# A change to a kernel

A Trainium2 kernel in raw Bass. Each change is traced through the code before it is run; then its result is given, and at the end why.

## The inputs

From the reference program:

~~~python
kernel_name = 'mk_prb_d1_jaxref_r8_6b6292'
~~~

The reference program's inputs, by name, type and shape:

~~~text
L0_attn_x: float32 [1, 1024, 256]
L0_attn_Wq: float32 [256, 2048]
L0_attn_Wk: float32 [256, 2048]
L0_attn_Wv: float32 [256, 2048]
L0_attn_Wproj: float32 [2048, 256]
L0_attn_q_rms_w: float32 [128]
L0_attn_k_rms_w: float32 [128]
L0_attn_subln_w: float32 [128]
L0_ffn_weight: float8_e4m3fn [256, 256]
L0_ffn_weight_scale: float32 []
L0_ffn_input_scale: bfloat16 []
~~~

## The kernel

This version passes the check below. Parts that the changes do not touch are left out, as marked.

~~~python
import numpy as np
import concourse.bass as bass
from concourse import mybir
from contextlib import ExitStack
def build_block(nc, x, wq, wk, wv, wproj, q_w, k_w, sub_w, ffn_w, ffn_ws, ffn_xs, out):
    f32, f32r, bf16 = mybir.dt.float32, mybir.dt.float32r, mybir.dt.bfloat16
    i32, u8 = mybir.dt.int32, mybir.dt.uint8
    ALU, ACT, AX = mybir.AluOpType, mybir.ActivationFunctionType, mybir.AxisListType
    P = 128
    T, C = x.shape[0], x.shape[1]
    D = q_w.shape[0]
    H = wq.shape[1] // D
    NT = T // P
    KT = C // P
    NPAIR = NT // 2
    EPS = 1e-5
    SCALE = float(D) ** -0.5
    BIG = 1e30
    E4M3_MAX = 448.0
    ORDER = [7, 0, 6, 1, 5, 2, 4, 3]
    GROUPS = [sorted(ORDER[:4], reverse=True), sorted(ORDER[4:], reverse=True)]
    RANK = {i: (g, GROUPS[g].index(i)) for g in range(2) for i in GROUPS[g]}
    CHUNKS = [[(j, min(j + 4, i + 1)) for j in range(0, i + 1, 4)] for i in ORDER]
    CHUNK0 = [sum(len(c) for c in CHUNKS[:s]) for s in range(NT + 1)]
    CPH = CHUNK0[NT]
    MISC = ["ss0", "proj0a", "proj0b", "qkT0", "ss1", "qkT1", "qkT2", "qkT3", "proj1a", "proj1b"]
    JOB_BANK = {"ss0": "qkv", "proj0b": "yT", "ss1": "yT", "qkT2": "qkv", "proj1a": "qkv"}
    TAIL_BANK = {"ss0": "qkv", "proj0a": "small", "proj0b": None, "ss1": "big0", "proj1a": "qkv", "proj1b": "big1"}
    MISC_FIRST = [m for m in MISC if m.startswith("qkT")]
    MISC_LAST = [m for m in MISC if not m.startswith("qkT")]
    MISC_TAIL = ["ss0", "proj0a", "ss1", "proj0b", "proj1a", "proj1b"]
    def misc_done(h, job):
        if isinstance(h, int) and h < 0:
            return int(job[3]) + 1
        if isinstance(h, int) and h == 0:
            return NPAIR + MISC_FIRST.index(job) + 1
        base = NPAIR + len(MISC_FIRST) + (h - 1) * len(MISC)
        if isinstance(h, int) and h == H - 1:
            return base + MISC_LAST.index(job) + 1
        if isinstance(h, int) and h == H:
            return base - len(MISC) + len(MISC_LAST) + MISC_TAIL.index(job) + 1
        return base + MISC.index(job) + 1
    def past(eng, sem, count):
        if not isinstance(count, int) or count > 0:
            eng.wait_ge(sem, count)
    ctx = ExitStack()
    with ctx:
        def sb(name, shape, dt=f32):
            return ctx.enter_context(nc.sbuf_tensor(name, shape, dt))
        def pb(name, shape, dt=f32):
            return ctx.enter_context(nc.psum_tensor(name, shape, dt))
        def sem(name):
            return ctx.enter_context(nc.semaphore(name))
        ident = sb("ident", [P, P])
        ident_b = sb("ident_b", [P, P], bf16)
        ones = sb("ones", [P, 1])
# ... lines 57 to 59 left out
        acc = sb("acc", [P, NT, C])
# ... lines 61 to 81 left out
        neg_max = sb("neg_max", [P, 2, NT])
        row_sum = sb("row_sum", [P, 2, 2, 4])
        pT_hi = [sb(f"pT_hi{g}", [P, GROUPS[g][0] + 1, 4 * P], f32r) for g in range(2)]
        pT_lo = [sb(f"pT_lo{g}", [P, GROUPS[g][0] + 1, 4 * P], f32r) for g in range(2)]
        yT_hi = sb("yT_hi", [P, 2, 4 * P], f32r)
        yT_lo = sb("yT_lo", [P, 2, 4 * P], f32r)
        y_sq = sb("y_sq", [P, 2, 4 * P])
        y_ms = sb("y_ms", [P, 2, 4])
        y_el2 = sb("y_el2", [P, 2, 4])
        y_r = sb("y_r", [P, 2, 4])
        q_col = sb("q_col", [P, 4])
        stats = sb("stats", [P, NT, 6])
        mean_var = sb("mean_var", [P, NT, 2])
# ... lines 95 to 103 left out
        pT_ps = [pb(f"pT_ps{b}", [P, 512]) for b in range(2)]
        yT_ps = pb("yT_ps", [P, 512])
        qkv_ps = pb("qkv_ps", [P, 512])
        misc = pb("misc", [P, 512])
# ... lines 108 to 129 left out
        ffn_added = sem("ffn_added")
# ... lines 131 to 148 left out
        probs_ready = sem("probs_ready")
        pT_ready = sem("pT_ready")
        pT_hi_done = sem("pT_hi_done")
        pT_split = sem("pT_split")
        yT_ready = sem("yT_ready")
        y_hi_done = sem("y_hi_done")
        y_squared = sem("y_squared")
        y_split = sem("y_split")
        ss_ready = sem("ss_ready")
        el2_ready = sem("el2_ready")
        y_normed = sem("y_normed")
        proj_ready = sem("proj_ready")
        misc_read = sem("misc_read")
        stored = sem("stored")
        block = ctx.enter_context(nc.Block())
# ... lines 164 to 169 left out
        def over_heads(eng, body):
            body(0, 0, None)
            body(1, 1, 0)
            with eng.Fori(1, H // 2 - 1) as pair:
                body(pair * 2, 0, pair)
                body(pair * 2 + 1, 1, None)
            body(H - 2, 0, NT - 1)
            body(H - 1, 1, None)
        def scale_qk(eng, h, k):
            eng.tensor_tensor(
                qk_n[:, k % 2], stage_of(h, k)[:, :, 0:2 * D].rearrange("p t (a d) -> p t a d", d=D),
                qk_r[:, k % 2, :].rearrange("p (t a) -> p t a", a=2).unsqueeze(3).broadcast_to([P, 2, 2, D]),
                ALU.mult).then_inc(qk_normed, 1)
        w8T_ps = misc[:, :].bitcast(bf16)
        WARM_UP = 24
        def qkv_bank(h, k):
            return yT_ps if isinstance(h, int) and k % 2 and (h == 0 or h == 1 and k <= 5) else qkv_ps
        def xT_bank(n):
            return (pT_ps[0][:, :], pT_ps[1][:, :], misc[:, :], score_small[:, :])[n]
        def first_ps(k):
            return (misc[:, :], score_small[:, :], score_big[:, 0:4 * P], score_big[:, 4 * P:8 * P])[k]
        def stage_of(h, k):
            if isinstance(h, int) and h == 0 and k >= 2:
                room = bias[:, 1, :] if k == 2 else probs[:, 1, :]
                return room[:, 0:6 * D].rearrange("p (t n) -> p t n", t=2)
            return stage[:, k % 2]
        def squares_of(h, k):
            if isinstance(h, int) and h == 0 and k % 2:
                return y_sq[:, 0, :].rearrange("p (t n) -> p t n", t=2)
            return squares[:, :, :]
        def bank_of(h, job):
            if isinstance(h, int) and h == H:
                return TAIL_BANK[job]
            if is_last(h) and job == "ss1":
                return None
            return JOB_BANK.get(job)
        def job_ps(h, job):
            return {"yT": yT_ps[:, :], "qkv": qkv_ps[:, :], "small": score_small[:, :], "big0": score_big[:, 0:4 * P],
                    "big1": score_big[:, 4 * P:8 * P]}.get(bank_of(h, job), misc[:, :])
        def bias_xn(t):
            return bias[:, t // 4, (t % 4) * C:(t % 4 + 1) * C]
        def is_last(h):
            return isinstance(h, int) and h == H - 1
        def score_at(i):
            w = (i + 1) * P
            if i < 4:
                return score_small, 0, [(0, w)]
            if w == 640:
                return score_big, 128, [(0, 384), (384, 640)]
            return score_big, 0, [(0, 512), (512, w)]
        @block.sync
        def _(sp):
            for n in range(2):
                half = slice(n * NT // 2, (n + 1) * NT // 2)
                sp.dma_start(acc[:, half, :], x_v[:, half, :]).then_inc(x_loaded[n], 16)
            def load_w(h, par):
                for n, w in enumerate((wq_v, wk_v, wv_v)):
                    sp.dma_start(w_raw[:, par, :, n * D:(n + 1) * D], w[:, :, h, :]).then_inc(w_loaded[par], 16)
            def load_wp(h, par):
                sp.dma_start(wp_raw[:, par, :], wp_v[:, h, :]).then_inc(wp_loaded[par], 16)
            load_w(0, 0)
            load_w(1, 1)
            load_wp(0, 0)
            def head(h, par, tile):
                if not (isinstance(h, int) and h + 2 >= H):
                    sp.wait_ge(w_split, h + 1)
                    load_w(h + 2, par)
                if not is_last(h):
                    past(sp, wp_split, h)
                    load_wp(h + 1, 1 - par)
            over_heads(sp, head)
            for g in range(2):
                for n, i in enumerate(GROUPS[g]):
                    if n % 2 == 0:
                        sp.wait_ge(misc_read, misc_done(H, f"proj{g}{'ab'[n // 2]}"))
                    sp.dma_start(out_v[:, i, :], acc[:, i, :]).then_inc(stored, 16)
            sp.wait_ge(stored, 16 * NT)
        @block.gpsimd
        def _(pool):
            steps = [0]
            def link(ins):
                steps[0] += 1
                ins.then_inc(pool_step, 1)
                pool.wait_ge(pool_step, steps[0])
# ... lines 254 to 257 left out
            pool.wait_ge(const_ready, 1)
            pool.tensor_copy(ident_b[:, :], ident[:, :]).then_inc(const_ready, 1)
            pool.memset(ones[:, :], 1.0)
            for h in range(H):
                pool.memset(slopes[:, h:h + 1], float(np.float32(2.0 ** (-0.5 * (h + 1)))))
            for n in range(2):
                at = slice(n * NT // 2, (n + 1) * NT // 2)
                pool.wait_ge(var_ready, n + 1)
                pool.tensor_tensor(rstd[:, at], rstd[:, at], minus_half[:, at], ALU.pow).then_inc(rstd_ready, 1)
            link(pool.iota(dist[:, :], pattern=[[-1, T]], base=T - P, channel_multiplier=1,
                           allow_small_or_imprecise_dtypes=True))
            pool.affine_select(out=dist[:, :], in_=dist[:, :], compare_op=ALU.is_ge, fill=BIG, base=T - P,
                               pattern=[[-1, T]], channel_multiplier=1).then_inc(const_ready, 1)
            def split_w(h, par):
                pool.wait_ge(w_loaded[par], 48 * (h // 2 + 1) if isinstance(h, int) else (h - par) * 24 + 48)
                past(pool, qkv_ready, (h - 1) * NT)
                pool.nop(nofuse=True)
                pool.tensor_copy(w_hi[:, par], w_raw[:, par]).then_inc(w_hi_done, 1)
                pool.wait_ge(w_hi_done, h + 1)
                pool.tensor_tensor(w_lo[:, par], w_raw[:, par], w_hi[:, par].bitcast(f32),
                                   ALU.subtract).then_inc(w_split, 1)
            def split_wp(h, par):
                pool.wait_ge(wp_loaded[par], 16 * (h // 2 + 1) if isinstance(h, int) else (h - par) * 8 + 16)
                past(pool, proj_ready, (h - 1) * 4)
                pool.nop(nofuse=True)
                pool.tensor_scalar(wp_raw[:, par], wp_raw[:, par], q_col[:, 3:4], None,
                                   ALU.mult).then_inc(wp_scaled, 1)
                pool.wait_ge(wp_scaled, h + 1)
                pool.nop(nofuse=True)
                pool.tensor_copy(wp_hi[:, par], wp_raw[:, par]).then_inc(wp_hi_done, 1)
                pool.wait_ge(wp_hi_done, h + 1)
                pool.tensor_tensor(wp_lo[:, par], wp_raw[:, par], wp_hi[:, par].bitcast(f32),
                                   ALU.subtract).then_inc(wp_split, 1)
            def norm_qk(h, k):
                n = NPAIR * h + k
                pool.wait_ge(qk_meansq, n + 1)
                pool.tensor_tensor(qk_r[:, k % 2, :], qk_ms[:, k % 2, :], minus_half[:, 0:4],
                                   ALU.pow).then_inc(qk_r_ready, 1)
                if isinstance(h, int) and h == 0:
                    return
                pool.wait_ge(qk_r_ready, n + 1)
                past(pool, qkT_ready, n - 1)
                scale_qk(pool, h, k)
            def norm_y(h, g, now):
                pool.wait_ge(misc_read, misc_done(now, f"ss{g}"))
                pool.tensor_tensor(y_r[:, g, :], y_ms[:, g, :], minus_half[:, 0:4], ALU.pow).then_inc(y_normed, 1)
            pool.wait_ge(w_split, 1)
            split_w(1, 1)
            for k in range(NPAIR):
                norm_qk(0, k)
            pool.wait_ge(small_loaded, 80)
            def head(h, par, tile):
                first, last = isinstance(h, int) and h == 0, is_last(h)
                if not first:
# ... lines 312 to 327 left out
        def _(pe):
            def product(dst, a_hi, a_lo, b_hi, b_lo, start=True, stop=True):
                pe.matmul(dst, a_hi, b_hi, start=start, stop=False)
                pe.matmul(dst, a_hi, b_lo, start=False, stop=False)
                return pe.matmul(dst, a_lo, b_hi, start=False, stop=stop)
            def bank_free(h, job):
                if isinstance(h, int) and h < 0:
                    return
                tail = isinstance(h, int) and h == H
                jobs = MISC_TAIL if tail else MISC_LAST if is_last(h) else MISC
                if isinstance(h, int) and h == 0:
                    jobs = MISC_FIRST
                bank = bank_of(h, job)
                if tail and bank in ("small", "big0", "big1"):
                    pe.wait_ge(scores_masked, NT * H)
                    return
                if job == "ss0":
                    pe.wait_ge(qkv_read, min(NT * (h + 1) + 1, NT * H) if isinstance(h, int) else NT * h + NT + 1)
                    pe.wait_ge(misc_read, misc_done(h - 1, "qkT2" if isinstance(h, int) and h == 1 else "proj1a"))
                    return
                same = [m for m in jobs[:jobs.index(job)] if bank_of(h, m) == bank and (m != "ss0" or tail)]
                if same:
                    pe.wait_ge(misc_read, misc_done(h, same[-1]))
                elif bank == "qkv":
                    pe.wait_ge(qkv_read, NT * (min(h + 2, H) if isinstance(h, int) else h + 2))
                elif bank == "yT":
                    pe.wait_ge(y_split, 2 * h)
                else:
                    before = "qkT3" if isinstance(h, int) and h <= 1 else "proj1b"
                    pe.wait_ge(misc_read, misc_done(h - 1, before))
            def project(h, par, k):
                if k == 0:
                    pe.wait_ge(w_split, h + 1)
                past(pe, qkv_read, NT * h + k - (1 if isinstance(h, int) and (h == 0 or h == 1 and 1 <= k <= 6) else 0))
                if k == 0 and not (isinstance(h, int) and h <= 1):
                    pe.wait_ge(misc_read, misc_done(h - 2, "proj1a" if not (isinstance(h, int) and h == 2) else "qkT2"))
                if k == 1 and not (isinstance(h, int) and h <= 1):
                    pe.wait_ge(misc_read, misc_done(h - 1, "ss0"))
                for kt in range(KT):
                    at = (slice(None), kt, slice(k * P, (k + 1) * P))
                    last = product(qkv_bank(h, k)[:, 0:3 * D], xT_hi[at], xT_lo[at], w_hi[:, par, kt], w_lo[:, par, kt],
                                   start=kt == 0, stop=kt == KT - 1)
                last.then_inc(qkv_ready, 1)
            def transpose_qk(h, par, k, now):
                bank_free(now, f"qkT{k}")
                pe.wait_ge(qk_normed, NPAIR * h + k + 1)
                ps = first_ps(k) if isinstance(now, int) and now < 0 else job_ps(0, f"qkT{k}")
                for a in range(2):
                    for t in range(2):
                        last = pe.transpose(ps[:, (2 * a + t) * P:(2 * a + t + 1) * P],
                                            qk_n[:, k % 2, t, a, :], ident[:, :])
                last.then_inc(qkT_ready, 1)
            def score(h, par, s):
                i, n = ORDER[s], NT * h + s
                if s == 0:
                    pe.wait_ge(misc_read, misc_done(h - 1, "qkT3"))
                past(pe, scores_masked, n - 1)
                ps, at, parts = score_at(i)
                q = (slice(None), par, slice(i * P, (i + 1) * P))
                for a, b in parts:
                    last = product(ps[:, at + a:at + b], qT_hi[q], qT_lo[q], kT_hi[:, par, a:b], kT_lo[:, par, a:b])
                last.then_inc(scores_ready, 1)
            def transpose_probs(h, s):
                pe.wait_ge(probs_ready, NT * h + s + 1)
                for k, (a, b) in enumerate(CHUNKS[s]):
                    c = CPH * h + CHUNK0[s] + k
                    ps = pT_ps[(CHUNK0[s] + k) % 2]
                    past(pe, pT_split, c - 1)
                    for j in range(a, b):
                        last = pe.transpose(ps[:, (j - a) * P:(j - a + 1) * P],
                                            probs[:, s % 2, j * P:(j + 1) * P], ident[:, :])
                    last.then_inc(pT_ready, 1)
            def attend(h, par, g, half):
                nj = GROUPS[g][0] + 1
                weight = [sum(i >= j for i in GROUPS[g]) for j in range(nj)]
                cut = next(j for j in range(nj + 1) if 2 * sum(weight[:j]) >= sum(weight))
                if half == 0:
                    pe.wait_ge(pT_split, CPH * h + CHUNK0[4 * (g + 1)])
                    pe.wait_ge(v_split, NPAIR * (h + 1))
                    past(pe, y_split, 2 * h + g)
                    if g == 0 and not (isinstance(h, int) and h == 0):
                        pe.wait_ge(misc_read, misc_done(h, "ss1"))
                    elif g == 0:
                        pe.wait_ge(qkv_read, NT + 6)
                for j in range(0, cut) if half == 0 else range(cut, nj):
                    w = weight[j] * P
                    last = product(yT_ps[:, 0:w], v_hi[:, par, j, :], v_lo[:, par, j, :],
                                   pT_hi[g][:, j, 0:w], pT_lo[g][:, j, 0:w], start=j == 0, stop=j == nj - 1)
                if half == 1:
                    last.then_inc(yT_ready, 1)
            def sum_squares(h, g, now):
                bank_free(now, f"ss{g}")
                pe.wait_ge(y_squared, 2 * h + g + 1)
                for r in range(4):
                    last = pe.matmul(job_ps(h + 1, f"ss{g}")[:, r:r + 1], y_sq[:, g, r * P:(r + 1) * P], ones[:, 0:1],
                                     start=True, stop=True)
                last.then_inc(ss_ready, 1)
            def project_out(h, par, g, half, now):
                bank_free(now, f"proj{g}{'ab'[half]}")
                if isinstance(now, int) and now == 1 and (g, half) == (0, 0):
                    pe.wait_ge(w8T_read, 1)
                if half == 0:
                    pe.wait_ge(y_split, 2 * h + g + 1)
                    pe.wait_ge(wp_split, h + 1)
                for r in (2 * half, 2 * half + 1):
                    at = (slice(None), g, slice(r * P, (r + 1) * P))
                    last = product(job_ps(h + 1, f"proj{g}{'ab'[half]}")[:, (r % 2) * C:(r % 2 + 1) * C], yT_hi[at], yT_lo[at],
                                   wp_hi[:, par], wp_lo[:, par])
                last.then_inc(proj_ready, 1)
            pe.wait_ge(const_ready, 2)
            for _ in range(WARM_UP):
                pe.matmul(score_big[:, 0:4 * P], ident_b[:, :], ident_b[:, :].unsqueeze(1).broadcast_to([P, 4, P]),
                          start=True, stop=True)
            def transpose_x(n):
                half, kt = n // KT, n % KT
                pe.wait_ge(xn_ready, 4 * half + 4)
                for t in range(4):
                    last = pe.transpose(xT_bank(n)[:, t * P:(t + 1) * P],
                                        bias_xn(4 * half + t)[:, kt * P:(kt + 1) * P], ident[:, :])
                last.then_inc(xT_ready, 1)
            for n in range(2 * KT):
# ... lines 449 to 462 left out
            def transpose_w8():
                pe.wait_ge(wb_ready, 1)
                pe.wait_ge(misc_read, misc_done(0, "qkT3"))
                for o in range(KT):
                    for i in range(KT):
                        last = pe.transpose(w8T_ps[:, (i * KT + o) * P:(i * KT + o + 1) * P],
                                            wb[:, o, i * P:(i + 1) * P], ident_b[:, :])
                last.then_inc(w8T_ready, 1)
            def ffn(h, t):
                pe.wait_ge(xq_ready, t + 1)
                pe.wait_ge(y_split, 2 * h)
                for kt in range(KT):
                    last = pe.matmul(yT_ps[:, 0:C], xqT[:, kt, :], w8T[:, kt, :], start=kt == 0, stop=kt == KT - 1)
                last.then_inc(ffn_ready, 1)
            def head(h, par, tile):
                first, last = isinstance(h, int) and h == 0, is_last(h)
                for s in range(NT):
                    if s == 2 and not last and not first:
                        project(h + 1, 1 - par, 2)
                    if s < NT - 1:
                        score(h, par, s + 1)
                    elif not last:
                        score(h + 1, 1 - par, 0)
                    if s == 0:
                        if not last and not first:
                            project(h + 1, 1 - par, 0)
                        if not first:
                            attend(h - 1, 1 - par, 1, 0)
                            sum_squares(h - 1, 0, h)
                    if s == 1:
                        if not last and not first:
                            project(h + 1, 1 - par, 1)
                        if not first:
                            attend(h - 1, 1 - par, 1, 1)
                    if s == 3 and tile is not None:
                        ffn(h, tile)
                    if s in (2, 3, 4):
                        if not last and s > 2:
                            project(h + 1, 1 - par, 2 * s - 2)
                        if s == 4 and not first:
                            sum_squares(h - 1, 1, h)
                        elif not first:
                            if s == 3 and tile is not None:
                                pe.wait_ge(ffn_added, tile + 1)
                            project_out(h - 1, 1 - par, 0, s - 2, h)
                        if not last:
                            project(h + 1, 1 - par, 2 * s - 1)
# ... lines 510 to 515 left out
                    if s == 6:
                        if not last:
                            transpose_qk(h + 1, 1 - par, 3, h)
                        attend(h, par, 0, 1)
                        if not first:
                            project_out(h - 1, 1 - par, 1, 0, h)
                    if s == 7 and last:
                        project_out(h - 1, 1 - par, 1, 1, h)
                    transpose_probs(h, s)
                    if s == 7 and first:
                        transpose_w8()
                    if s == 7 and not first and not last:
                        project_out(h - 1, 1 - par, 1, 1, h)
            over_heads(pe, head)
            sum_squares(H - 1, 0, H)
            project_out(H - 1, 1, 0, 0, H)
            attend(H - 1, 1, 1, 0)
            attend(H - 1, 1, 1, 1)
            project_out(H - 1, 1, 0, 1, H)
            sum_squares(H - 1, 1, H)
            project_out(H - 1, 1, 1, 0, H)
            project_out(H - 1, 1, 1, 1, H)
        @block.scalar
        def _(act):
            def copy_qkv(h, k):
                n, pair = NT * h + k, NPAIR * h + k // 2
                act.wait_ge(qkv_ready, n + 1)
                if k % 2 == 0 and not (isinstance(h, int) and h == 0):
                    last = k // 2 + 1 if isinstance(h, int) and h == 1 and k <= 2 else pair - 1
                    act.wait_ge(v_split, last)
                    act.wait_ge(qk_normed, last)
                act.activation(stage_of(h, k // 2)[:, k % 2, :], qkv_bank(h, k)[:, 0:3 * D], ACT.Copy).then_inc(qkv_read, 1)
            def square_qk(h, k):
                n = NPAIR * h + k
                act.wait_ge(qkv_read, 2 * n + 2)
                past(act, qk_meansq, n - (1 if isinstance(h, int) and h == 0 else 0))
                act.activation(squares_of(h, k), stage_of(h, k)[:, :, 0:2 * D], ACT.Square).then_inc(qk_squared, 1)
            def qk_hi(h, par, k):
                ps = first_ps(k) if isinstance(h, int) and h == 0 else job_ps(0, f"qkT{k}")
                act.wait_ge(qkT_ready, NPAIR * h + k + 1)
                at = slice(2 * k * P, (2 * k + 2) * P)
                act.activation(qT_hi[:, par, at], ps[:, 0:2 * P], ACT.Copy, scale=q_col[:, 2:3])
                act.activation(kT_hi[:, par, at], ps[:, 2 * P:4 * P], ACT.Copy).then_inc(qkT_hi_done, 1)
            def exps(h, par, s):
                i, n = ORDER[s], NT * h + s
                g, r = RANK[i]
                act.wait_ge(scores_masked, n + 1)
                act.activation(probs[:, s % 2, 0:(i + 1) * P], probs[:, s % 2, 0:(i + 1) * P], ACT.Exp,
                               bias=neg_max[:, par, s:s + 1], scale=-1.0,
                               accum_out=row_sum[:, par, g, r:r + 1]).then_inc(probs_ready, 1)
            def probs_hi(h, s):
                g, r = RANK[ORDER[s]]
                for k, (a, b) in enumerate(CHUNKS[s]):
                    act.wait_ge(pT_ready, CPH * h + CHUNK0[s] + k + 1)
                    act.activation(pT_hi[g][:, a:b, r * P:(r + 1) * P],
                                   pT_ps[(CHUNK0[s] + k) % 2][:, 0:(b - a) * P].rearrange("p (j t) -> p j t", t=P),
                                   ACT.Copy).then_inc(pT_hi_done, 1)
            def y_out(h, g):
                act.wait_ge(yT_ready, 2 * h + g + 1)
                act.activation(y_sq[:, g, :], yT_ps[:, :], ACT.Square).then_inc(y_squared, 1)
                act.activation(yT_hi[:, g, :], yT_ps[:, :], ACT.Copy).then_inc(y_hi_done, 1)
            def make_bias(h, par):
                past(act, scores_masked, NT * (h - 1))
                if isinstance(h, int) and h == 1:
                    act.wait_ge(v_split, NPAIR)
                act.activation(bias[:, par, :], dist[:, :], ACT.Copy, scale=slopes[:, bass.ds(h, 1)]
                               ).then_inc(bias_ready, 1)
            act.dma_start(q_col[:, 0:1], q_w).then_inc(small_loaded, 16)
# ... lines 584 to 588 left out
            act.wait_ge(w_loaded[0], 48)
            act.activation(w_hi[:, 0], w_raw[:, 0], ACT.Copy).then_inc(w_hi_done, 1)
            for n in range(2 * KT):
                half, kt = n // KT, n % KT
                act.wait_ge(xT_ready, n + 1)
                act.activation(xT_hi[:, kt, half * 512:(half + 1) * 512], xT_bank(n),
                               ACT.Copy).then_inc(xT_hi_done, 1)
            for k in range(NT):
                copy_qkv(0, k)
# ... lines 598 to 610 left out
            square_qk(1, 0)
            def head(h, par, tile):
                first, last = isinstance(h, int) and h == 0, is_last(h)
                for s in range(NT):
                    if s % 2:
                        exps(h, par, s)
                    if s > 0:
                        probs_hi(h, s - 1)
                    elif not first:
                        probs_hi(h - 1, NT - 1)
                    if s == 4 and not last:
                        qk_hi(h + 1, 1 - par, 0)
                    if s in (1, 2, 3, 4) and not last and not (first and s == 1):
                        copy_qkv(h + 1, [0, 1, 2, 4, 6][s])
                    if s == 6 and not last:
                        qk_hi(h + 1, 1 - par, 2)
                    if s == 0 and not last and not first:
                        copy_qkv(h + 1, 0)
                    if s % 2 == 0:
                        exps(h, par, s)
                    if s == 5 and not last:
                        qk_hi(h + 1, 1 - par, 1)
                    if s == 1 and not last and not first:
                        square_qk(h + 1, 0)
                    if s == 5 and not last:
                        make_bias(h + 1, 1 - par)
                    if s == 2 and not first:
                        if tile is not None:
                            act.wait_ge(xq_ready, tile + 1)
                        y_out(h - 1, 1)
                    if s in (2, 3, 4) and not last:
                        copy_qkv(h + 1, 2 * s - 1)
                        square_qk(h + 1, s - 1)
                    if s == 6 and not last:
                        qk_hi(h + 1, 1 - par, 3)
                    if isinstance(h, int) and (h, s) == (1, 1):
                        act.wait_ge(w8T_ready, 1)
                        act.activation(w8T[:, :, :].rearrange("p k o -> p (k o)"), w8T_ps[:, 0:KT * C],
                                       ACT.Copy).then_inc(w8T_read, 1)
                    if s == 7:
                        y_out(h, 0)
            over_heads(act, head)
            probs_hi(H - 1, NT - 1)
            y_out(H - 1, 1)
        @block.vector
        def _(dve):
            steps = [0]
            def link(ins):
                steps[0] += 1
                ins.then_inc(dve_step, 1)
                dve.wait_ge(dve_step, steps[0])
            def mean_squares(h, k):
                n = NPAIR * h + k
                dve.wait_ge(qk_squared, n + 1)
                past(dve, qk_normed, n - 1)
                dve.tensor_reduce(qk_ms[:, k % 2, :], squares_of(h, k).rearrange("p t (a d) -> p (t a) d", d=D),
                                  AX.X, ALU.add).then_inc(qk_summed, 1)
                dve.wait_ge(qk_summed, n + 1)
                dve.tensor_scalar(qk_ms[:, k % 2, :], qk_ms[:, k % 2, :], 1.0 / D, EPS,
                                  ALU.mult, ALU.add).then_inc(qk_meansq, 1)
            def split_v(h, par, k):
                n = NPAIR * h + k
                dve.wait_ge(qkv_read, 2 * n + 2)
                past(dve, yT_ready, 2 * (h - 1))
                v = stage_of(h, k)[:, :, 2 * D:3 * D]
                dve.tensor_copy(v_hi[:, par, 2 * k:2 * k + 2, :], v).then_inc(v_hi_done, 1)
                dve.wait_ge(v_hi_done, n + 1)
                dve.tensor_tensor(v_lo[:, par, 2 * k:2 * k + 2, :], v, v_hi[:, par, 2 * k:2 * k + 2, :].bitcast(f32),
                                  ALU.subtract).then_inc(v_split, 1)
            def qk_lo(h, par, k):
                ps = first_ps(k) if isinstance(h, int) and h == 0 else job_ps(0, f"qkT{k}")
                dve.wait_ge(qkT_hi_done, NPAIR * h + k + 1)
                at = slice(2 * k * P, (2 * k + 2) * P)
                dve.scalar_tensor_tensor(qT_lo[:, par, at], ps[:, 0:2 * P], q_col[:, 2:3],
                                         qT_hi[:, par, at].bitcast(f32), ALU.mult, ALU.subtract)
                dve.tensor_tensor(kT_lo[:, par, at], ps[:, 2 * P:4 * P], kT_hi[:, par, at].bitcast(f32),
                                  ALU.subtract).then_inc(misc_read, 1)
            def mask(h, par, s):
                i, n = ORDER[s], NT * h + s
                ps, at, _ = score_at(i)
                w = (i + 1) * P
                dve.wait_ge(scores_ready, n + 1)
                if s == 0:
                    dve.wait_ge(bias_ready, h + 1)
                s2, h2 = (s - 2, h) if s >= 2 else (s - 2 + NT, h - 1)
                past(dve, pT_ready, CPH * h2 + CHUNK0[s2 + 1])
                dve.nop(nofuse=True)
                dve.tensor_tensor_reduce(out=probs[:, s % 2, 0:w], in0=ps[:, at:at + w],
                                         in1=bias[:, par, (NT - 1 - i) * P:(NT - 1 - i) * P + w],
                                         scale=1.0, scalar=3.0e38, op0=ALU.add, op1=ALU.min,
                                         accum_out=neg_max[:, par, s:s + 1]).then_inc(scores_masked, 1)
            def probs_lo(h, s):
                g, r = RANK[ORDER[s]]
                for k, (a, b) in enumerate(CHUNKS[s]):
                    dve.wait_ge(pT_hi_done, CPH * h + CHUNK0[s] + k + 1)
                    dve.tensor_tensor(pT_lo[g][:, a:b, r * P:(r + 1) * P],
                                      pT_ps[(CHUNK0[s] + k) % 2][:, 0:(b - a) * P].rearrange("p (j t) -> p j t", t=P),
                                      pT_hi[g][:, a:b, r * P:(r + 1) * P].bitcast(f32),
                                      ALU.subtract).then_inc(pT_split, 1)
            def y_lo(h, g):
                dve.wait_ge(y_hi_done, 2 * h + g + 1)
                dve.tensor_tensor(yT_lo[:, g, :], yT_ps[:, :], yT_hi[:, g, :].bitcast(f32),
                                  ALU.subtract).then_inc(y_split, 1)
            def y_mean(h, par, g):
                dve.scalar_tensor_tensor(y_el2[:, g, :], row_sum[:, par, g, :], EPS, row_sum[:, par, g, :],
                                         ALU.mult, ALU.mult).then_inc(el2_ready, 1)
                dve.wait_ge(el2_ready, 2 * h + g + 1)
                dve.wait_ge(ss_ready, 2 * h + g + 1)
                dve.scalar_tensor_tensor(y_ms[:, g, :], job_ps(h + 1, f"ss{g}")[:, 0:4], 1.0 / D, y_el2[:, g, :],
                                         ALU.mult, ALU.add).then_inc(misc_read, 1)
            def add_out(h, g, half):
                dve.wait_ge(proj_ready, 4 * h + 2 * g + half + 1)
                dve.wait_ge(y_normed, 2 * h + g + 1)
                for r in (2 * half, 2 * half + 1):
                    t = GROUPS[g][r]
                    last = dve.scalar_tensor_tensor(acc[:, t, :], job_ps(h + 1, f"proj{g}{'ab'[half]}")[:, (r % 2) * C:(r % 2 + 1) * C],
                                                    y_r[:, g, r:r + 1], acc[:, t, :], ALU.mult, ALU.add)
                last.then_inc(misc_read, 1)
            def tiles_of(half):
                return range(half * NT // 2, (half + 1) * NT // 2)
            def moments(half):
                dve.wait_ge(x_loaded[half], 16)
                for t in tiles_of(half):
                    last = dve.bn_stats(stats[:, t, :], acc[:, t, :])
                link(last)
            def variances(half):
                for t in tiles_of(half):
                    last = dve.bn_aggr(mean_var[:, t, :], stats[:, t, :])
                link(last)
                at = slice(tiles_of(half)[0], tiles_of(half)[-1] + 1)
                dve.tensor_scalar(rstd[:, at], mean_var[:, at, 1], EPS, None, ALU.add).then_inc(var_ready, 1)
            def normed(half):
                dve.wait_ge(rstd_ready, half + 1)
                for t in tiles_of(half):
                    dve.tensor_scalar(bias_xn(t), acc[:, t, :], mean_var[:, t, 0:1], rstd[:, t:t + 1],
                                      ALU.subtract, ALU.mult).then_inc(xn_ready, 1)
# ... lines 747 to 757 left out
            for n in range(2 * KT):
                half, kt = n // KT, n % KT
                at = slice(half * 512, (half + 1) * 512)
                dve.wait_ge(xT_hi_done, n + 1)
                dve.tensor_tensor(xT_lo[:, kt, at], xT_bank(n), xT_hi[:, kt, at].bitcast(f32),
                                  ALU.subtract).then_inc(xT_read, 1)
            def quantize_x(t):
                u, m = (y_sq[:, 1, i * 2 * P:(i + 1) * 2 * P] for i in range(2))
                tokens = slice(t * P, (t + 1) * P) if isinstance(t, int) else bass.ds(t * P, P)
                parts = (xT_hi[:, :, tokens], xT_lo[:, :, tokens])
                def then(step, ins):
                    ins.then_inc(x_stepped, 1)
                    dve.wait_ge(x_stepped, t * 6 + step)
                flat = "p (k t) -> p k t"
                then(1, dve.tensor_tensor(u.rearrange(flat, t=P), parts[0].bitcast(f32), parts[1].bitcast(f32), ALU.add))
                then(2, dve.tensor_scalar(u, u, ffn_s[:, 1:2], E4M3_MAX, ALU.mult, ALU.min))
                then(3, dve.tensor_scalar(u, u, -E4M3_MAX, None, ALU.max))
                then(4, dve.tensor_scalar(m.bitcast(i32), u.bitcast(i32), 0x7F800000, None, ALU.bitwise_and))
                then(5, dve.tensor_scalar(m, m, 2.0 ** -6, 1.5 * 2.0 ** 20, ALU.max, ALU.mult))
                then(6, dve.tensor_tensor(u, u, m, ALU.add))
                dve.tensor_tensor(xqT[:, :, :].rearrange("p k t -> p (k t)"), u, m, ALU.subtract).then_inc(xq_ready, 1)
            code, sign, mag = y_sq[:, 0, :].bitcast(i32), y_sq[:, 0, :], y_sq[:, 1, :]
            wide = wb[:, :, :].rearrange("p k i -> p (k i)")
            dve.wait_ge(w8_loaded, 16)
            link(dve.tensor_copy(code, w8[:, :, :].rearrange("p k i -> p (k i)")))
            link(dve.tensor_scalar(mag.bitcast(i32), code, 0x7F, 20, ALU.bitwise_and, ALU.logical_shift_left))
            dve.tensor_scalar(sign, code, 128, -2.0, ALU.is_ge, ALU.mult)
            link(dve.tensor_scalar(mag.bitcast(i32), mag.bitcast(i32), 112 << 23, None, ALU.bitwise_or))
            link(dve.tensor_scalar(mag, mag, 256.0, None, ALU.mult))
            link(dve.tensor_scalar(wide, mag, 2.0, -(2.0 ** -6), ALU.mult, ALU.add))
            link(dve.tensor_tensor(mag, mag, wide, ALU.min))
            dve.scalar_tensor_tensor(wide, sign, 1.0, mag, ALU.add, ALU.mult).then_inc(wb_ready, 1)
            def norm_first(k):
                dve.wait_ge(qk_r_ready, k + 1)
                past(dve, qkT_ready, k - 1)
                scale_qk(dve, 0, k)
            mean_squares(0, 0)
# ... lines 795 to 803 left out
            qk_lo(0, 0, 1)
            qk_lo(0, 0, 2)
            qk_lo(0, 0, 3)
            mask(0, 0, 0)
            for k in (1, 2, 3):
                split_v(0, 0, k)
            def add_ffn(t):
                dve.wait_ge(ffn_ready, t + 1)
                rows = acc[:, t, :] if isinstance(t, int) else acc[:, bass.ds(t, 1), :].rearrange("p t c -> p (t c)")
                dve.scalar_tensor_tensor(rows, yT_ps[:, 0:C], ffn_s[:, 3:4], rows, ALU.mult, ALU.add
                                         ).then_inc(ffn_added, 1)
            def head(h, par, tile):
                first, last = isinstance(h, int) and h == 0, is_last(h)
                for s in range(NT):
                    if s == 3 and tile is not None:
                        add_ffn(tile)
                    if s in (3, 5) and not last:
                        mean_squares(h + 1, 1 if s == 3 else 3)
                    if s > 0:
                        probs_lo(h, s - 1)
                    if s in (4, 5) and not last:
                        qk_lo(h + 1, 1 - par, s - 4)
# ... lines 826 to 832 left out
                    elif not last:
                        mask(h + 1, 1 - par, 0)
                    if first and s == 4:
                        link(dve.tensor_copy(ffn_s[:, 0:1], xs_b[:, :]))
                        link(dve.reciprocal(ffn_s[:, 1:2], ffn_s[:, 0:1]))
                        dve.tensor_tensor(ffn_s[:, 3:4], ffn_s[:, 0:1], ffn_s[:, 2:3], ALU.mult)
                    if s == 0 and not first:
                        if not (isinstance(h, int) and h == 1):
                            add_out(h - 2, 1, 1)
                        y_mean(h - 1, 1 - par, 0)
                    if s == 0 and tile is not None:
                        quantize_x(tile)
                    if s == 6 and not last:
                        qk_lo(h + 1, 1 - par, 3)
# ... lines 847 to 869 left out
def kernel(L0_attn_x, L0_attn_Wq, L0_attn_Wk, L0_attn_Wv, L0_attn_Wproj, L0_attn_q_rms_w, L0_attn_k_rms_w,
# ... lines 871 to 885 left out
    for name, a in shaped.items():
        a = np.ascontiguousarray(a)
        arrays["in_" + name] = a
        aps[name] = nc.dram_tensor("in_" + name, a.shape, mybir.dt.from_np(a.dtype), kind="ExternalInput").ap()
    rows, cols = shaped["x"].shape
    out = nc.dram_tensor("out", (rows, cols), mybir.dt.float32, kind="ExternalOutput").ap()
# ... lines 892 to 895 left out
~~~

## The check

Each version is built for the chip and then run in the instruction-level simulator with its race detector on. The run must end, and the outputs must be finite and agree with the reference within bounds. A version can fail by a data race, a semaphore race, a deadlock, NaN or inf, wrong values, a read of memory that it has not written, or a refusal by the build. The simulator fills memory that was never written with NaN and refuses most reads of bytes that still belong to an earlier tile. The race detector takes semaphore waits and drains, with what follows from them, as order. Queue order serves between TensorE's matmuls and transposes, except in the row-tile case below; on another engine it does not order a compute instruction's write after an earlier compute instruction's read, whatever the distance. It also counts as data races, when nothing orders them, two engines on one PSUM bank and 32-partition quadrant, reads included; two matmuls from different row tiles of one tiling mode into one bank and quadrant; and two Pool instructions in which different Q7 cores both read or both write the same 16 partitions, the cores being counted from each operand's start partition. A wait on an engine's compute instruction covers its earlier compute instructions. Most reads of SBUF or PSUM bytes last written under another tensor's name are refused, padding included.

## Change 1, to the kernel above

~~~diff
--- before.py
+++ after.py
@@ -85,7 +85,8 @@
         pT_lo = [sb(f"pT_lo{g}", [P, GROUPS[g][0] + 1, 4 * P], f32r) for g in range(2)]
         yT_hi = sb("yT_hi", [P, 2, 4 * P], f32r)
         yT_lo = sb("yT_lo", [P, 2, 4 * P], f32r)
-        y_sq = sb("y_sq", [P, 2, 4 * P])
+        y_raw = sb("y_raw", [P, 2, 4 * P])
+        y_ss = sb("y_ss", [P, 2, 4])
         y_ms = sb("y_ms", [P, 2, 4])
         y_el2 = sb("y_el2", [P, 2, 4])
         y_r = sb("y_r", [P, 2, 4])
@@ -152,9 +153,10 @@
         pT_split = sem("pT_split")
         yT_ready = sem("yT_ready")
         y_hi_done = sem("y_hi_done")
-        y_squared = sem("y_squared")
+        y_copied = sem("y_copied")
         y_split = sem("y_split")
-        ss_ready = sem("ss_ready")
+        y_turned = sem("y_turned")
+        y_summed = sem("y_summed")
         el2_ready = sem("el2_ready")
         y_normed = sem("y_normed")
         proj_ready = sem("proj_ready")
@@ -195,7 +197,7 @@
             return stage[:, k % 2]
         def squares_of(h, k):
             if isinstance(h, int) and h == 0 and k % 2:
-                return y_sq[:, 0, :].rearrange("p (t n) -> p t n", t=2)
+                return y_raw[:, 0, :].rearrange("p (t n) -> p t n", t=2)
             return squares[:, :, :]
         def bank_of(h, job):
             if isinstance(h, int) and h == H:
@@ -351,7 +353,7 @@
                 elif bank == "qkv":
                     pe.wait_ge(qkv_read, NT * (min(h + 2, H) if isinstance(h, int) else h + 2))
                 elif bank == "yT":
-                    pe.wait_ge(y_split, 2 * h)
+                    pe.wait_ge(y_hi_done, 2 * h)
                 else:
                     before = "qkT3" if isinstance(h, int) and h <= 1 else "proj1b"
                     pe.wait_ge(misc_read, misc_done(h - 1, before))
@@ -404,7 +406,7 @@
                 if half == 0:
                     pe.wait_ge(pT_split, CPH * h + CHUNK0[4 * (g + 1)])
                     pe.wait_ge(v_split, NPAIR * (h + 1))
-                    past(pe, y_split, 2 * h + g)
+                    past(pe, y_hi_done, 2 * h + g)
                     if g == 0 and not (isinstance(h, int) and h == 0):
                         pe.wait_ge(misc_read, misc_done(h, "ss1"))
                     elif g == 0:
@@ -415,13 +417,13 @@
                                    pT_hi[g][:, j, 0:w], pT_lo[g][:, j, 0:w], start=j == 0, stop=j == nj - 1)
                 if half == 1:
                     last.then_inc(yT_ready, 1)
-            def sum_squares(h, g, now):
+            def transpose_y(h, g, now):
                 bank_free(now, f"ss{g}")
-                pe.wait_ge(y_squared, 2 * h + g + 1)
+                pe.wait_ge(y_copied, 2 * h + g + 1)
                 for r in range(4):
-                    last = pe.matmul(job_ps(h + 1, f"ss{g}")[:, r:r + 1], y_sq[:, g, r * P:(r + 1) * P], ones[:, 0:1],
-                                     start=True, stop=True)
-                last.then_inc(ss_ready, 1)
+                    at = slice(r * P, (r + 1) * P)
+                    last = pe.transpose(job_ps(h + 1, f"ss{g}")[:, at], y_raw[:, g, at], ident[:, :])
+                last.then_inc(y_turned, 1)
             def project_out(h, par, g, half, now):
                 bank_free(now, f"proj{g}{'ab'[half]}")
                 if isinstance(now, int) and now == 1 and (g, half) == (0, 0):
@@ -470,7 +472,7 @@
                 last.then_inc(w8T_ready, 1)
             def ffn(h, t):
                 pe.wait_ge(xq_ready, t + 1)
-                pe.wait_ge(y_split, 2 * h)
+                pe.wait_ge(y_hi_done, 2 * h)
                 for kt in range(KT):
                     last = pe.matmul(yT_ps[:, 0:C], xqT[:, kt, :], w8T[:, kt, :], start=kt == 0, stop=kt == KT - 1)
                 last.then_inc(ffn_ready, 1)
@@ -488,7 +490,7 @@
                             project(h + 1, 1 - par, 0)
                         if not first:
                             attend(h - 1, 1 - par, 1, 0)
-                            sum_squares(h - 1, 0, h)
+                            transpose_y(h - 1, 0, h)
                     if s == 1:
                         if not last and not first:
                             project(h + 1, 1 - par, 1)
@@ -500,7 +502,7 @@
                         if not last and s > 2:
                             project(h + 1, 1 - par, 2 * s - 2)
                         if s == 4 and not first:
-                            sum_squares(h - 1, 1, h)
+                            transpose_y(h - 1, 1, h)
                         elif not first:
                             if s == 3 and tile is not None:
                                 pe.wait_ge(ffn_added, tile + 1)
@@ -527,12 +529,12 @@
                     if s == 7 and not first and not last:
                         project_out(h - 1, 1 - par, 1, 1, h)
             over_heads(pe, head)
-            sum_squares(H - 1, 0, H)
+            transpose_y(H - 1, 0, H)
             project_out(H - 1, 1, 0, 0, H)
             attend(H - 1, 1, 1, 0)
             attend(H - 1, 1, 1, 1)
             project_out(H - 1, 1, 0, 1, H)
-            sum_squares(H - 1, 1, H)
+            transpose_y(H - 1, 1, H)
             project_out(H - 1, 1, 1, 0, H)
             project_out(H - 1, 1, 1, 1, H)
         @block.scalar
@@ -572,8 +574,16 @@
                                    ACT.Copy).then_inc(pT_hi_done, 1)
             def y_out(h, g):
                 act.wait_ge(yT_ready, 2 * h + g + 1)
-                act.activation(y_sq[:, g, :], yT_ps[:, :], ACT.Square).then_inc(y_squared, 1)
+                act.activation(y_raw[:, g, :], yT_ps[:, :], ACT.Copy).then_inc(y_copied, 1)
                 act.activation(yT_hi[:, g, :], yT_ps[:, :], ACT.Copy).then_inc(y_hi_done, 1)
+            def square_y(h, g):
+                act.wait_ge(y_turned, 2 * h + g + 1)
+                act.wait_ge(y_split, 2 * h + g + 1)
+                for r in range(4):
+                    at = slice(r * P, (r + 1) * P)
+                    last = act.activation(y_raw[:, g, at], job_ps(h + 1, f"ss{g}")[:, at], ACT.Square,
+                                          accum_out=y_ss[:, g, r:r + 1])
+                last.then_inc(y_summed, 1)
             def make_bias(h, par):
                 past(act, scores_masked, NT * (h - 1))
                 if isinstance(h, int) and h == 1:
@@ -614,6 +624,8 @@
                 for s in range(NT):
                     if s % 2:
                         exps(h, par, s)
+                    if s == 1 and not first:
+                        square_y(h - 1, 0)
                     if s > 0:
                         probs_hi(h, s - 1)
                     elif not first:
@@ -634,6 +646,8 @@
                         square_qk(h + 1, 0)
                     if s == 5 and not last:
                         make_bias(h + 1, 1 - par)
+                    if s == 4 and not first:
+                        square_y(h - 1, 1)
                     if s == 2 and not first:
                         if tile is not None:
                             act.wait_ge(xq_ready, tile + 1)
@@ -651,7 +665,9 @@
                         y_out(h, 0)
             over_heads(act, head)
             probs_hi(H - 1, NT - 1)
+            square_y(H - 1, 0)
             y_out(H - 1, 1)
+            square_y(H - 1, 1)
         @block.vector
         def _(dve):
             steps = [0]
@@ -709,14 +725,14 @@
                                       ALU.subtract).then_inc(pT_split, 1)
             def y_lo(h, g):
                 dve.wait_ge(y_hi_done, 2 * h + g + 1)
-                dve.tensor_tensor(yT_lo[:, g, :], yT_ps[:, :], yT_hi[:, g, :].bitcast(f32),
+                dve.tensor_tensor(yT_lo[:, g, :], y_raw[:, g, :], yT_hi[:, g, :].bitcast(f32),
                                   ALU.subtract).then_inc(y_split, 1)
             def y_mean(h, par, g):
                 dve.scalar_tensor_tensor(y_el2[:, g, :], row_sum[:, par, g, :], EPS, row_sum[:, par, g, :],
                                          ALU.mult, ALU.mult).then_inc(el2_ready, 1)
                 dve.wait_ge(el2_ready, 2 * h + g + 1)
-                dve.wait_ge(ss_ready, 2 * h + g + 1)
-                dve.scalar_tensor_tensor(y_ms[:, g, :], job_ps(h + 1, f"ss{g}")[:, 0:4], 1.0 / D, y_el2[:, g, :],
+                dve.wait_ge(y_summed, 2 * h + g + 1)
+                dve.scalar_tensor_tensor(y_ms[:, g, :], y_ss[:, g, :], 1.0 / D, y_el2[:, g, :],
                                          ALU.mult, ALU.add).then_inc(misc_read, 1)
             def add_out(h, g, half):
                 dve.wait_ge(proj_ready, 4 * h + 2 * g + half + 1)
@@ -762,7 +778,7 @@
                 dve.tensor_tensor(xT_lo[:, kt, at], xT_bank(n), xT_hi[:, kt, at].bitcast(f32),
                                   ALU.subtract).then_inc(xT_read, 1)
             def quantize_x(t):
-                u, m = (y_sq[:, 1, i * 2 * P:(i + 1) * 2 * P] for i in range(2))
+                u, m = (y_raw[:, 1, i * 2 * P:(i + 1) * 2 * P] for i in range(2))
                 tokens = slice(t * P, (t + 1) * P) if isinstance(t, int) else bass.ds(t * P, P)
                 parts = (xT_hi[:, :, tokens], xT_lo[:, :, tokens])
                 def then(step, ins):
@@ -776,7 +792,7 @@
                 then(5, dve.tensor_scalar(m, m, 2.0 ** -6, 1.5 * 2.0 ** 20, ALU.max, ALU.mult))
                 then(6, dve.tensor_tensor(u, u, m, ALU.add))
                 dve.tensor_tensor(xqT[:, :, :].rearrange("p k t -> p (k t)"), u, m, ALU.subtract).then_inc(xq_ready, 1)
-            code, sign, mag = y_sq[:, 0, :].bitcast(i32), y_sq[:, 0, :], y_sq[:, 1, :]
+            code, sign, mag = y_raw[:, 0, :].bitcast(i32), y_raw[:, 0, :], y_raw[:, 1, :]
             wide = wb[:, :, :].rearrange("p k i -> p (k i)")
             dve.wait_ge(w8_loaded, 16)
             link(dve.tensor_copy(code, w8[:, :, :].rearrange("p k i -> p (k i)")))
~~~

### Trace

1. Hunks in order.
- `y_sq` is renamed `y_raw`, same shape; `y_ss` [P,2,4] is new, 32 bytes per partition.
- Semaphores: `y_squared` and `ss_ready` go; `y_copied`, `y_turned`, `y_summed` come. The net is plus one.
- `squares_of`, `quantize_x` and `code/sign/mag` use the new name.
- Three PE waits (`bank_free` for "yT", `attend`, `ffn`) move from `y_split` to `y_hi_done`.
- `sum_squares` becomes `transpose_y`: four transposes filling 512 columns of the ss bank, where four columns were written before.
- ACT: `y_out` copies instead of squaring. `square_y` is new and called at s == 1, at s == 4 and twice in the tail. It squares from PSUM into `y_raw` with an accumulator into `y_ss`.
- DVE: `y_lo` reads `y_raw`; `y_mean` reads `y_ss` after `y_summed`.

2. Is the arithmetic the same? `yT_ps` holds D rows by 512 tokens, and `v_hi[:, par, j, :]` fills all 128 rows, so D = 128. The transpose of `y_raw[:, g, at]` puts tokens on partitions. Square with `accum_out=y_ss[:, g, r:r + 1]` then sums over D per token, in the column the ones-matmul gave. `yT_lo` is now the fp32 copy minus `yT_hi`, the same difference as before. The transpose has fp32 input, identity and output. Each of the four outputs overwrites its own columns and nothing accumulates. Values agree.

3. Are the moved PE waits enough for `yT_ps`? Its y readers are now the two activations in `y_out`, and `y_hi_done` sits on the second. `y_lo` no longer reads the bank. For h = 1, `attend(0, 0, 1, 0)` waits for `y_hi_done` 1, and proj0b and `ffn` wait for 2. The separate `ffn_added` wait still protects the ffn result. No bank overlap follows from this.

4. Does `yT_hi` lose an order with `y_lo`? `y_out(h,0)` rewrites it after `attend(h,0)`. Earlier on PE, `project_out(h-1,0,0)` waited for `y_split`. For g = 1, `project_out(h-1,1,0)` at s == 6 precedes `attend(h,1)` in the next head. The order still follows.

5. Wider ss writes: does anything live share the bank?
- ss0 uses qkv. `bank_free` waits for `qkv_read` NT*(h+1)+1, that is `copy_qkv(h+1,0)`, and for proj1a of the previous head (qkT2 for h = 1). The next `project(h+1,1)` waits for `misc_done(h,"ss0")`, incremented by `y_mean`, which waits for `y_summed`. ACT's read is therefore finished.
- ss1 uses yT after proj0b is read. The next writer, `attend(h,0,0)`, waits for ss1.
- In the last head ss1 uses misc: its `same` gives proj0a, and proj1b then waits for ss1. proj1a there reuses qkv without naming ss0, but `attend(H-1,0)` earlier on PE waited for ss1, whose count lies above ss0.
- In the tail ss0 uses qkv, and proj1a waits for `misc_done(H,"ss0")`. ss1 uses big0, after all `scores_masked`; proj1b uses big1, the next 512 columns.
`job_ps(h + 1, ...)` is the same expression on PE and ACT, so both select one bank. The Trainium skill's PSUM page names any two engines on one bank and quadrant as a collision; these waits keep them apart.

6. `square_y` overwrites `y_raw`. Are earlier readers done? It waits for `y_turned` (PE) and `y_split` (`y_lo` on DVE), both 2h+g+1. Its write also follows the Copy through `y_copied` to PE and back. The next `y_out(h,1)` write follows `yT_ready`. Before that, `attend(h,0)` waited for `misc_done(h,"ss1")`, which is `y_mean(h-1,1)` and so `y_summed`. For g = 0 the same wait covers `y_mean(h-1,0)`, earlier in the DVE order. The write after write is ordered by semaphores.

7. `quantize_x(tile)` writes `y_raw[:, 1]` on DVE at s == 0, although `y_lo` read it earlier on the same engine. The order is y_lo, `y_split`, ACT `square_y`, `y_summed`, and the wait in `y_mean(h-2,1)` of the previous head. Then `y_out(h-1,1)` waits for `xq_ready`. Heads without a tile do not need that wait. The first uses (squares of head 0, `code`, `mag`) keep the places they had.

8. `y_ss` reuse: `square_y(h,g)` follows `y_turned`, after an attend that waited for `misc_read` of the previous `y_mean`. Four accumulators write distinct columns, and `y_summed` on the last covers the earlier ones.

9. Deadlock at s == 0/1. DVE sits in `y_mean(h-1,0)` until ACT passes `exps(h,1)` and `square_y`. Does `exps(h,1)` need DVE work behind `y_mean`? The mask branch ending in `elif not last: mask(h + 1, ...)` is printed above `y_mean`; its first arm is left out, but `mask(0,0,0)` ahead of the loop and the arm for the next head imply mask s+1. Thus mask(h,1) is issued first. PE's `score(h,1)` is at the head of s == 0, and `transpose_y` needs copy 0, which ACT issues at s == 0. `y_split` 2(h-1)+1 was already required before the old sum: `attend(h-1,1,0)` waited for it and stood in front of it, so `y_lo` stands before `y_mean` on DVE. No cycle.

10. Deadlock at s == 4. ACT holds copy 7 behind `square_y(h-1,1)`, while PE issues `transpose_y` before `project(h+1,7)`. PE's needs there, proj0b and `y_copied`, could not have depended on copy 7 in the passing version, because project 7 followed the sum. `y_split` 2h was needed by proj0b, whose add precedes ss1 in MISC. In the last head the transpose needs only proj0a and the copy. The loop closes without a cycle.

11. Tail. ACT runs `probs_hi`, `square_y` 0, `y_out`, `square_y` 1. PE transposes 0, attends, then transposes 1, which matches. `square_y(H-1,g)` needs `y_lo` before `y_mean` in the DVE tail. Those lines (847 to 869) are left out, and for the last head the old PE waits do not force that order. This stays an open reservation, not a finding.

12. Legality: ACT reads PSUM and writes fp32 SBUF. DVE takes two SBUF inputs starting at partition 0. `y_raw` is written by `y_out` before every new read. Space grows by 32 bytes; the total cannot be formed.

13. Forecast: the printed lines show no fault. The riskiest access is ACT's square over `y_raw`, closed by `act.wait_ge(y_split, 2 * h + g + 1)` with the `y_turned` wait. The remaining doubt is the unseen DVE tail order, where a hang could arise. A pass is expected.

Verdict before the run: it passes the check (chance of passing: 83 in 100).

### Result

The version failed with a data race.

~~~text
RaceCondition: Single-core race (core 0)
READ(acc) without proper synchronization with prior op WRITE(acc) which is DVE instruction #924, but this READ is only synchronized with DVE instructions through #921.
Prior Instruction I-3776 : DVE TensorScalarPtr out=[dt.float32@acc_set+1536:[[2048, 128], [1, 256]]] in=[dt.float32@misc_set+256:[[512, 128], [1, 256]], dt.float32@y_r_set+1:[[8, 128], [1, 1]], dt.float32@acc_set+1536:[[2048, 128], [1, 256]]] op0=AluOpType.mult reverse0=False op1=AluOpType.add reverse1=False apply_transpose=False is_tensor_scalar_addr=False is_scalar_tensor_tensor=True is_tensor_tensor_scan=False negate_second_output=False  update:S[misc_read]++1
Current Instruction I-3790 : DVE TensorScalarPtr out=[dt.float32@acc_set:R[DVE_tmp_3788][[2048, 128], [1, 256]]] in=[dt.float32@yT_ps_set:[[512, 128], [1, 256]], dt.float32@ffn_s_set+3:[[4, 128], [1, 1]], dt.float32@acc_set:R[DVE_tmp_3788][[2048, 128], [1, 256]]] op0=AluOpType.mult reverse0=False op1=AluOpType.add reverse1=False apply_transpose=False is_tensor_scalar_addr=False is_scalar_tensor_tensor=True is_tensor_tensor_scan=False negate_second_output=False  update:S[ffn_added]++1
~~~

## Trying a fix

The message names two DVE instructions. The prior one, #924 (I-3776), writes `acc` at 1536 = 6 * 256, reads `misc` at 256 and `y_r` at 1, and raises `misc_read`: it is the second row of `add_out(h - 1, 0, 0)`. The current one, I-3790, is `add_ffn`, ordered only through #921. It waits for `ffn_ready` alone. Formerly `ffn` on PE waited for `y_split` 2 * h, hence for `y_lo(h - 1, 1)`, which likely stands after that `add_out`, so `ffn_ready` carried its completion back. Change 1 made this wait `y_hi_done`, an ACT count that does not include the add. A repair must put the add's completion before `add_ffn`; restoring this one wait does so. The `y_hi_done` waits in `attend` and `bank_free` guard the bank only and stay.

~~~diff
--- before.py
+++ after.py
@@ -473,5 +473,5 @@
             def ffn(h, t):
                 pe.wait_ge(xq_ready, t + 1)
-                pe.wait_ge(y_hi_done, 2 * h)
+                pe.wait_ge(y_split, 2 * h)
                 for kt in range(KT):
                     last = pe.matmul(yT_ps[:, 0:C], xqT[:, kt, :], w8T[:, kt, :], start=kt == 0, stop=kt == KT - 1)
~~~

`y_split` at 2 * h covers the DVE work up to `y_lo(h - 1, 1)`, and through it the ACT copies that read `yT_ps`, so both `acc` and the bank are guarded as in the passing kernel. The wait adds no semaphore, space or count, and `y_lo` needs nothing from `ffn`. What remains is the left-out DVE tail, where `square_y` needs `y_lo` before `y_mean`, and any race this one hid. A pass is likely. Chance of passing: 82 in 100.

The patched version passed the check.

The run confirms that `y_split` in `ffn` supplies the missing order; the patched version was not run on a chip. It cures the fault: `add_ffn` again follows completed DVE work. It gives up one moved wait, so `ffn` can no longer start before `y_lo` ends; the rest of the change stays. The place of `y_lo` after `add_out` was a guess at left-out lines, marked likely; the pass bears it out, since only that place lets the restored wait cover the add. Another place to mend is `add_ffn` itself: a DVE wait there for `misc_read` at the count of proj0a would order the read directly and leave the moved wait in `ffn` alone.

## Why change 1 failed

The deciding rule is the check's: on engines other than TensorE, order comes from semaphore waits and drains, not from the queue. The Trainium skill's VectorE page likewise says that DRAIN does not make a same-engine read-after-write safe. Before the change, the `y_split` wait in `ffn` protected the read. Chip harm is unclear: that page measured stale reads between consecutive ops, removed by one intervening DVE op, and `y_lo` lies between, as the patched run bears out.

The trace in hindsight. Step 3 stopped short. What it says of the bank holds, but it tested the wait moved in `ffn` only for `yT_ps`: "The separate `ffn_added` wait still protects the ffn result." It assumed that the wait guarded nothing except the bank. `xq_ready` also brings DVE work into `ffn_ready`, but from s == 0, and no step visited `rows` in `add_ffn`, which reads and rewrites `acc`.

The printed code showed the danger: `add_out` writes `acc[:, t, :]`, `add_ffn` reads `acc[:, bass.ds(t, 1), :]` on the same engine, and nothing in `add_ffn` waits for the former. The `tile` argument runs through the tiles of `acc`, so the overlap is real.

Step 13's "no fault" fell with it. The tail hang that step 11 left open was not what the run reported, and the patched version passed with the tail unchanged, so it has no such hang in the simulator.

To carry over. When a wait is moved from a semaphore that one engine increments to one that another engine increments, list every later read or write that relied on the old chain, on any engine. Include accesses by the engine that incremented the old semaphore, and buffers that the moved wait does not name, here `acc` on DVE. Each needs its order from another chain, from the old wait or, between two accesses of one engine, from an explicit drain.
